# A change to a kernel

A Trainium2 kernel in raw Bass for eight cores. Each change is traced through the code before it is run; then its result is given, and at the end why.

## The inputs

From the reference program:

~~~python
kernel_name = 'mk_hybrid_d2_jaxref_1024_d737d4'
~~~

The reference program's inputs, by name, type and shape, before any split over the cores:

~~~text
L0_attn_a_x: float32 [8, 2048, 1024]
L0_attn_a_W_qkv: float32 [3072, 1024]
L0_attn_a_W_out: float32 [1024, 1024]
L0_attn_a_b_out: float32 [1024]
L0_attn_b_W_q: float32 [1024, 1024]
L0_attn_b_W_k: float32 [1024, 1024]
L0_attn_b_W_v: float32 [1024, 1024]
L0_attn_b_W_o: float32 [1024, 1024]
L0_attn_b_k_lod1: float32 [64, 2048]
L0_attn_b_v_lod1: float32 [64, 2048]
L0_attn_b_k_lod2: float32 [64, 2048]
L0_attn_b_v_lod2: float32 [64, 2048]
L0_ffn_w12: float32 [8, 2048, 1024]
L0_ffn_w3: float32 [8, 1024, 1024]
L0_ffn_shared_w1: float32 [4096, 1024]
L0_ffn_shared_w2: float32 [4096, 1024]
L0_ffn_shared_w3: float32 [1024, 4096]
L0_ffn_router_w: float32 [8, 1024]
L0_ffn_expert_bias: float32 [8]
L1_attn_a_W_DQ: float32 [1024, 32]
L1_attn_a_b_DQ: float32 [32]
L1_attn_a_W_UQ: float32 [32, 1024]
L1_attn_a_b_UQ: float32 [1024]
L1_attn_a_W_DKV: float32 [1024, 32]
L1_attn_a_b_DKV: float32 [32]
L1_attn_a_W_UK: float32 [32, 1024]
L1_attn_a_b_UK: float32 [1024]
L1_attn_a_W_UV: float32 [32, 1024]
L1_attn_a_b_UV: float32 [1024]
L1_attn_a_W_QR: float32 [32, 256]
L1_attn_a_b_QR: float32 [256]
L1_attn_a_W_KR: float32 [1024, 32]
L1_attn_a_b_KR: float32 [32]
L1_attn_a_W_O: float32 [1024, 1024]
L1_attn_a_b_O: float32 [1024]
L1_attn_b_Wq_w: float32 [1024, 1024]
L1_attn_b_Wq_b: float32 [1024]
L1_attn_b_Wk_w: float32 [1024, 1024]
L1_attn_b_Wk_b: float32 [1024]
L1_attn_b_Wv_w: float32 [1024, 1024]
L1_attn_b_Wv_b: float32 [1024]
L1_attn_b_Wo_w: float32 [1024, 1024]
L1_attn_b_Wo_b: float32 [1024]
L1_ffn_ln_gamma: float32 [1024]
L1_ffn_ln_beta: float32 [1024]
L1_ffn_mu: float32 [1024, 16, 16]
L1_ffn_scale: float32 [1]
L1_ffn_w1: float32 [16, 1024, 256]
L1_ffn_b1: float32 [16, 256]
L1_ffn_w2: float32 [16, 256, 1024]
L1_ffn_b2: float32 [16, 1024]
~~~

## The kernel

This version passes the check below. Parts that the changes do not touch are left out, as marked.

~~~python
# ... lines 1 to 6 stand in the diff
F32 = mybir.dt.float32
BF16 = mybir.dt.bfloat16
AF = mybir.ActivationFunctionType
ALU = mybir.AluOpType
AX = mybir.AxisListType
BF = ml_dtypes.bfloat16
D = 1024
N = 2048
NT = N // 128
DC = D // 128
NBIG = 80.0
BAND_OFF = 2048
STEP_OFF = 2432
ENGINES = ("tensor", "vector", "scalar", "gpsimd", "sync")
ALL_STEPS = ("l0a", "moe", "l0b", "moe", "l1a", "smoe", "l1b", "smoe")
def _f(a):
    return np.ascontiguousarray(np.asarray(a), dtype=np.float32)
def prep_weights(I):
    W = {}
    wqkv = np.asarray(I["L0_attn_a_W_qkv"])
    wr = wqkv.reshape(16, 3, 64, 1024)
    W["l0a_wqkvT"] = _f(np.concatenate([wr[:, 0].reshape(1024, 1024),
# ... lines 29 to 35 stand in the diff
    sw2 = np.asarray(I["L0_ffn_shared_w2"])
    sw3 = np.asarray(I["L0_ffn_shared_w3"])
    w12T = [np.ascontiguousarray(w12[e].T) for e in range(8)]
# ... lines 39 to 74 left out
    W["l1b_bq_col"] = _f(np.asarray(I["L1_attn_b_Wq_b"]).reshape(8, 128).T)
    W["l1b_wkT"] = _f(np.asarray(I["L1_attn_b_Wk_w"]).T)
    W["l1b_bk_col"] = _f(np.asarray(I["L1_attn_b_Wk_b"]).reshape(8, 128).T)
# ... lines 78 to 84 stand in the diff
    W["sm_scale"] = _f(np.asarray(I["L1_ffn_scale"]).reshape(1, 1))
    W["sm_w1"] = _f(I["L1_ffn_w1"])
    W["sm_b1"] = _f(np.asarray(I["L1_ffn_b1"]).reshape(16, 1, 256))
# ... lines 88 to 118 left out
    dqk = u - BAND_OFF - r
    W["mask_band"] = ((dqk >= 0) & (dqk <= 511)).astype(BF)
    u2 = np.arange(4992)[None, :]
# ... lines 122 to 160 stand in the diff
        return self._emit("vector", fn, "dve", wait)
    def s(self, fn, wait=None):
        return self._emit("scalar", fn, "act", wait)
    def g(self, fn, wait=None):
        return self._emit("gpsimd", fn, "gp", wait)
    def dma(self, fn, wait=None, q="sync", sem=None):
        return self._emit(q, fn, sem or ("Dsy" if q == "sync" else "Dgp"), wait)
    def dwait(self, tok, eng=None):
        s, cc = tok
        eng = eng or ("sync" if s == "Dsy" else "gpsimd")
        self._emit(eng, None, None, [tok])
    def mmgroup(self, entries):
        last = None
        nn = len(entries)
# ... lines 175 to 187 stand in the diff
        self.flush(self.blk)
    def flush(self, blk):
        for en in ENGINES:
            items = self.q[en]
            if not items:
# ... lines 193 to 207 stand in the diff
def _sbt(nc, name, shape, dt):
    _UNIQ[0] += 1
    return nc.sbuf_tensor(f"{name}_{_UNIQ[0]}", shape, dt)
def _pst(nc, name, shape, dt):
    _UNIQ[0] += 1
    return nc.psum_tensor(f"{name}_{_UNIQ[0]}", shape, dt)
def make_ctx(nc, es, p, W, io_names):
    c = Ctx()
    c.nc, c.es, c.p, c.W = nc, es, p, W
    c.hbm = {}
    for name, arr in W.items():
        dt = BF16 if arr.dtype == BF else F32
        c.hbm[name] = nc.dram_tensor(name, list(arr.shape), dt, kind="ExternalInput").ap()
    for name, shape, kind in io_names:
        c.hbm[name] = nc.dram_tensor(name, shape, F32, kind=kind).ap()
    sb = lambda nm, sh, dt=F32: es.enter_context(_sbt(nc, "S_" + nm, sh, dt))
    c.sb = sb
    c.xT = [sb(f"xT{i}", [128, N]) for i in range(DC)]
# ... lines 226 to 244 stand in the diff
def load_slab(c, hbm_name, dst_tiles, row0, nrows, col0, cols, idx0=None, dcol0=0):
    p = c.p
    tok = None
    for i in range(nrows // 128):
        src = c.hbm[hbm_name]
        if idx0 is not None:
            src = src[idx0]
        tok = p.dma(lambda e, i=i, src=src: e.dma_start(
            out=dst_tiles[i][:, dcol0:dcol0 + cols],
            in_=src[row0 + 128 * i:row0 + 128 * (i + 1), col0:col0 + cols]), q="gpsimd")
    return tok
def load_small(c, hbm_name, dst_ap):
    return c.p.dma(lambda e, dst_ap=dst_ap: e.dma_start(out=dst_ap, in_=c.hbm[hbm_name]))
def emit_ln2(c, src, out, gcol=None, bcol=None):
    p, nc = c.p, c.nc
    src_bf = (src is c.yT)
    with scope(c) as _oses:
        row2 = _oses.enter_context(_sbt(nc, "lnrow2", [1, 2048], F32))
        row3 = _oses.enter_context(_sbt(nc, "lnrow3", [1, 2048], F32))
        _emit_ln2_body(c, src, out, gcol, bcol, row2, row3)
def _emit_ln2_body(c, src, out, gcol, bcol, row2, row3):
    p, nc = c.p, c.nc
    src_bf = (src is c.yT)
    with scope(c) as ses:
        E = ses.enter_context
# ... lines 270 to 278 left out
        for i in range(DC):
            b = i % 2
            if src_bf:
                mt = src[i]
                cp = None
            else:
                mt = mirc[b]
                cp = p.s(lambda e, i=i, b=b: e.activation(mirc[b][:], src[i][:], AF.Copy),
# ... lines 287 to 290 left out
            for nb in range(4):
                sl = slice(512 * nb, 512 * (nb + 1))
                p.t(lambda e, mt=mt, sl=sl, i=i: e.matmul(
                    ps_sum[:, sl], c.ones_col_bf[:], mt[:, sl],
                    start=(i == 0), stop=(i == DC - 1)), wait=[cp])
                last = p.t(lambda e, b=b, sl=sl, i=i: e.matmul(
                    ps_sq[:, sl], c.ones_col_bf[:], sqc[b][:, sl],
                    start=(i == 0), stop=(i == DC - 1)), wait=[sq])
# ... lines 299 to 313 left out
    with scope(c) as ses:
        E = ses.enter_context
# ... lines 316 to 320 left out
        for row, dst in ((row2, repR), (row3, repMR)):
# ... lines 322 to 329 left out
        for i in range(DC):
            st = src[i]
            dv = p.v(lambda e, st=st: e.tensor_mul(tscr[:], st[:], repR[:]))
            if gcol is None:
                p.g(lambda e, i=i: e.tensor_sub(out[i][:], tscr[:], repMR[:]), wait=[dv])
                p.bar(("vector", "gpsimd"))
            else:
                gv = p.g(lambda e: e.tensor_sub(uscr[:], tscr[:], repMR[:]), wait=[dv])
                p.v(lambda e, i=i: e.tensor_scalar(out[i][:], uscr[:],
                                                   gcol[:, i:i + 1], bcol[:, i:i + 1],
# ... lines 340 to 354 stand in the diff
        E = ses.enter_context
        sqb = E(_sbt(nc, "nb_sq", [128, N], BF16))
        r1 = E(_sbt(nc, "nb_r1", [1, 2], F32))
        psn = E(_pst(nc, "nb_ps", [1, N], F32))
        pb = E(_pst(nc, "nb_pb", [128, 2], F32))
        lastmm = None
        for j, tiles in enumerate((qtiles, ktiles)):
            ntl = len(tiles)
            for t, tl in enumerate(tiles):
                pp = tl.shape[0]
                sq = p.s(lambda e, tl=tl, pp=pp: e.activation(sqb[0:pp, :], tl[:],
                                                              AF.Square), wait=[lastmm])
                for nb in range(4):
                    sl = slice(512 * nb, 512 * (nb + 1))
                    lastmm = p.t(lambda e, pp=pp, sl=sl, t=t, ntl=ntl: e.matmul(
                        psn[:, sl], c.ones_col_bf[0:pp, 0:1], sqb[0:pp, sl],
                        start=(t == 0), stop=(t == ntl - 1)), wait=[sq])
            p.bar(("tensor", "vector"))
            p.v(lambda e, j=j: e.tensor_reduce(r1[:, j:j + 1], psn[:], AX.X, ALU.max))
            p.bar(("tensor", "vector"))
        p.v(lambda e: e.tensor_mul(r1[:, 0:1], r1[:, 0:1], r1[:, 1:2]))
        p.bar(("vector", "scalar"))
        p.s(lambda e: e.activation(r1[:, 0:1], r1[:, 0:1], AF.Ln))
        p.bar(("vector", "scalar"))
        p.s(lambda e: e.activation(r1[:, 0:1], r1[:, 0:1], AF.Exp, scale=0.5))
        p.bar(("vector", "scalar"))
        p.v(lambda e: e.tensor_scalar(r1[:, 0:1], r1[:, 0:1], 2.0, None, ALU.add))
        p.bar(("vector",))
        p.v(lambda e: e.tensor_scalar(r1[:, 1:2], r1[:, 0:1], NBIG, None, ALU.add))
        p.bar(("tensor", "vector"))
        for j in range(2):
            p.t(lambda e, j=j: e.matmul(pb[:, j:j + 1], c.ones_row[0:1, 0:128],
                                        r1[:, j:j + 1], start=True, stop=True))
# ... lines 388 to 592 stand in the diff
        E = ses.enter_context
        gatesT = E(_sbt(nc, "mgT", [8, N], BF16))
        grep = E(_sbt(nc, "mgrep", [128, N], F32))
        xe = [E(_sbt(nc, f"mxe{i}", [128, N], BF16)) for i in range(DC)]
        wsl = [E(_sbt(nc, f"mw{i}", [128, 512], BF16)) for i in range(DC)]
# ... lines 598 to 608 left out
        tok = load_small(c, "sel8", sel8[:])
        tok = load_slab(c, "moe_routerT", rsl, 0, D, 0, 8)
        tok2 = load_small(c, "moe_ebias_row", erow[:])
        p.dwait(tok)
        p.dwait(tok2)
        p.barall()
        with scope(c) as rses:
            rps = rses.enter_context(_pst(nc, "mrp", [128, 8], F32))
# ... lines 617 to 648 left out
        for ex in range(12):
# ... lines 650 to 662 left out
            for i in range(DC):
                tokw3 = p.dma(lambda e, i=i, ex=ex: e.dma_start(
                    out=w3sl[i][:], in_=c.hbm["moe_w3T"][ex, 128 * i:128 * (i + 1), :]),
                    q="gpsimd", sem="Dgw")
            with scope(c) as ases:
# ... lines 668 to 676 left out
                for ch in range(9):
                    if ch < 8:
                        tok = None
                        for i in range(DC):
                            tok = p.dma(lambda e, i=i, ch=ch, ex=ex: e.dma_start(
# ... lines 682 to 684 left out
                                q="gpsimd", sem=("Dga" if ch % 2 == 0 else "Dgb"),
                                wait=([slab_rd.get(ch - 2)] if i == 0 else None))
# ... lines 687 to 691 left out
                    for nb in range(4):
# ... lines 693 to 707 left out
                        sv = p.s(lambda e, b=b: e.activation(silu[:], pa1[b][:],
                                                             AF.Silu),
                                 wait=[l1, a2rd.get(j - 1)])
# ... lines 711 to 744 left out
def emit_outproj(c, wo_name, ao, rows0, nrows, with_bias_row=None, add_y=False):
# ... lines 746 to 748 left out
        E = ses.enter_context
        wos = [E(_sbt(nc, f"opw{i}", [128, D], BF16)) for i in range(nch)]
        brow = E(_sbt(nc, "opbr", [1, D], F32))
        tok = None
# ... lines 753 to 761 left out
        pps = [E(_pst(nc, f"opp{i}", [128, 512], F32)) for i in range(2)]
        done = {}
# ... lines 764 to 784 left out
def emit_l0b(c):
    p, nc = c.p, c.nc
    SC = 1.0 / 8.0
    HG, gd = 4, 256
    with scope(c) as ses:
        E = ses.enter_context
# ... lines 791 to 794 left out
        ao = [E(_sbt(nc, f"bo{i}", [128, N], BF16)) for i in range(2)]
        va = [E(_sbt(nc, f"bv{i}", [128, HG * 65], BF16)) for i in range(NT)]
        pt = [E(_sbt(nc, f"bp{i}", [128, 512], BF16)) for i in range(2)]
        wsl = [E(_sbt(nc, f"bw{i}", [128, gd], BF16)) for i in range(DC)]
# ... lines 799 to 805 left out
        mstep = sin2
# ... lines 807 to 810 left out
        tok = load_small(c, "ebig2", eb2[:])
# ... lines 812 to 1055 left out
    src = c.hbm[hbm_name]
    if idx0 is not None:
        src = src[idx0]
    return c.p.dma(lambda e, src=src, dst_ap=dst_ap: e.dma_start(out=dst_ap, in_=src),
                   q="gpsimd")
def emit_l1a(c):
    p, nc = c.p, c.nc
    SC = float(1.0 / np.sqrt(160.0))
    HG = 2
    with scope(c) as ses:
        E = ses.enter_context
# ... lines 1067 to 1085 left out
        tok = load_cast(c, "l1a_wqr", wqr[0:32, :])
# ... lines 1087 to 1240 left out
def emit_smoe(c):
    p, nc = c.p, c.nc
    with scope(c) as ses:
        E = ses.enter_context
        gcol = E(_sbt(nc, "sgc", [128, 8], F32))
        bcol = E(_sbt(nc, "sbc", [128, 8], F32))
        sscal = E(_sbt(nc, "ssc", [1, 1], F32))
        tok = load_small(c, "sm_gamma_col", gcol[:])
        tok = load_small(c, "sm_beta_col", bcol[:])
        tok = load_small(c, "sm_scale", sscal[:])
        p.dwait(tok)
        p.barall()
        emit_ln2(c, c.yT, c.yT, gcol=gcol, bcol=bcol)
# ... lines 1254 to 1265 left out
        tok = load_slab(c, "sm_mu", musb, 0, D, 0, 256)
# ... lines 1267 to 1455 left out
        with scope(c) as eses:
# ... lines 1457 to 1467 left out
            for ex in range(16):
# ... lines 1469 to 1475 left out
                p.dwait(tok2)
# ... lines 1477 to 1522 left out
        with scope(c) as oses:
            pps = [oses.enter_context(_pst(nc, f"sop{i}", [128, 512], F32))
                   for i in range(2)]
            done = {}
            for j in range(DC * 4):
                dc, nb = j // 4, j % 4
# ... lines 1529 to 1536 left out
                done[j] = p.v(lambda e, dc=dc, sl=sl, b=b: e.tensor_add(
                    c.xT[dc][:, sl], c.xT[dc][:, sl], pps[b][:]), wait=[last])
        p.barall()
# ... lines 1540 to 1555 stand in the diff
    elif stp == "l0b":
        emit_ln2(c, c.xT, c.yT)
        emit_l0b(c)
    elif stp == "l1a":
        emit_ln2(c, c.xT, c.yT)
        emit_l1a(c)
    elif stp == "smoe":
# ... lines 1563 to 1570 stand in the diff
            c.p.v(lambda e, i=i: e.tensor_copy(c.xT[i][:], c.yT[i][:]))
        c.p.barall()
        c.p.seal()
    else:
        raise ValueError(stp)
def build_program(W, steps):
    nc = bass.Bass("TRN2", target_bir_lowering=False)
    with ExitStack() as es:
# ... lines 1579 to 1583 left out
        tok = None
# ... lines 1585 to 1587 left out
        p.dwait(tok)
        p.barall()
        p.seal()
        for stp in steps:
            emit_step(c, stp)
        tok = None
        for i in range(DC):
            tok = p.dma(lambda e, i=i: e.dma_start(
                out=c.hbm["xout"][128 * i:128 * (i + 1), :], in_=c.xT[i][:]),
                wait=[("dve", p.cnt.get("dve", 0)), ("act", p.cnt.get("act", 0))])
        p.dwait(tok)
        p.seal()
    return nc
def kernel(**inputs):
    _ = (inputs["L0_attn_b_v_lod1"], inputs["L0_attn_b_k_lod2"],
         inputs["L0_attn_b_v_lod2"])
    W = prep_weights(inputs)
# ... lines 1605 to 1615 left out
~~~

## The check

Each version is built for the chip and then run in the instruction-level simulator with its race detector on. The run must end, and the outputs must be finite and agree with the reference within bounds. A version can fail by a data race, a semaphore race, a deadlock, NaN or inf, wrong values, a read of memory that it has not written, or a refusal by the build. The simulator fills memory that was never written with NaN and refuses most reads of bytes that still belong to an earlier tile.

## Change 1, to the kernel above

~~~diff
--- before.py
+++ after.py
@@ -1,6 +1,6 @@
 import numpy as np
 import ml_dtypes
-from contextlib import ExitStack
+from contextlib import ExitStack, contextmanager
 import concourse.bass as bass
 import concourse.mybir as mybir
 from concourse.bass_utils import run_bass_kernel_spmd
@@ -29,7 +29,7 @@
                                         wr[:, 1].reshape(1024, 1024),
                                         wr[:, 2].reshape(1024, 1024)], 0).T)
     W["l0a_woutT"] = _f(np.asarray(I["L0_attn_a_W_out"]).T)
-    W["l0a_bout_row"] = _f(np.asarray(I["L0_attn_a_b_out"]).reshape(1, 1024))
+    W["l0a_bout_col"] = _f(np.asarray(I["L0_attn_a_b_out"]).reshape(8, 128).T)
     w12 = np.asarray(I["L0_ffn_w12"])
     w3 = np.asarray(I["L0_ffn_w3"])
     sw1 = np.asarray(I["L0_ffn_shared_w1"])
@@ -78,7 +78,7 @@
     W["l1b_wvT"] = _f(np.asarray(I["L1_attn_b_Wv_w"]).T)
     W["l1b_bv_row"] = _f(np.asarray(I["L1_attn_b_Wv_b"]).reshape(1, 1024))
     W["l1b_woT"] = _f(np.asarray(I["L1_attn_b_Wo_w"]).T)
-    W["l1b_bo_row"] = _f(np.asarray(I["L1_attn_b_Wo_b"]).reshape(1, 1024))
+    W["l1b_bo_col"] = _f(np.asarray(I["L1_attn_b_Wo_b"]).reshape(8, 128).T)
     W["sm_mu"] = _f(np.asarray(I["L1_ffn_mu"]).reshape(1024, 256))
     W["sm_gamma_col"] = _f(np.asarray(I["L1_ffn_ln_gamma"]).reshape(8, 128).T)
     W["sm_beta_col"] = _f(np.asarray(I["L1_ffn_ln_beta"]).reshape(8, 128).T)
@@ -122,39 +122,53 @@
     W["mask_step"] = ((u2 - STEP_OFF - r) >= 0).astype(BF)
     return W
 class P:
+    ENG = {"tensor": "pe", "vector": "dve", "scalar": "act", "gpsimd": "gp"}
+    CHAIN = {"vector": "dve", "scalar": "act", "gpsimd": "gp"}
     def __init__(self, nc, es):
         self.nc = nc
         self.es = es
         self.q = {e: [] for e in ENGINES}
         self.sems = {}
         self.cnt = {}
+        self.passed = {e: {} for e in ENGINES}
     def sem(self, name):
         if name not in self.sems:
             self.sems[name] = self.es.enter_context(self.nc.semaphore(name))
             self.cnt[name] = 0
         return self.sems[name]
-    CHAIN = {"vector": "dve", "scalar": "act", "gpsimd": "gp"}
+    def put(self, eng, fn, inc, wait):
+        w = []
+        for it in wait:
+            if it is None:
+                continue
+            self.sem(it[0])
+            if self.passed[eng].get(it[0], 0) >= it[1]:
+                continue
+            self.passed[eng][it[0]] = it[1]
+            w = [x for x in w if x[0] != it[0]] + [it]
+        tok = None
+        if inc:
+            self.sem(inc)
+            self.cnt[inc] += 16 if inc.startswith("D") else 1
+            tok = (inc, self.cnt[inc])
+        self.q[eng].append((fn, inc, w))
+        return tok
+    def mm(self, fn, wait=(), inc=True):
+        return self.put("tensor", fn, "pe" if inc else None, wait)
+    def ve(self, fn, wait=()):
+        return self.put("vector", fn, "dve", wait)
+    def sc(self, fn, wait=()):
+        return self.put("scalar", fn, "act", wait)
+    def po(self, fn, wait=()):
+        return self.put("gpsimd", fn, "gp", wait)
     def _emit(self, eng, fn, inc, wait):
         w = []
         ch = self.CHAIN.get(eng)
         if ch is not None and fn is not None and inc == ch:
             prev = self.cnt.get(ch, 0)
             if prev > 0:
-                self.sem(ch)
                 w.append((ch, prev))
-        for it in (wait or []):
-            if it is None:
-                continue
-            s, cc = it
-            self.sem(s)
-            w.append((s, cc))
-        newc = None
-        if inc:
-            self.sem(inc)
-            self.cnt[inc] += 16 if inc.startswith("D") else 1
-            newc = self.cnt[inc]
-        self.q[eng].append((fn, inc, w))
-        return (inc, newc) if inc else None
+        return self.put(eng, fn, inc, w + list(wait or []))
     def t(self, fn, wait=None):
         return self._emit("tensor", fn, "pe", wait)
     def v(self, fn, wait=None):
@@ -175,13 +189,17 @@
         for i, (fn, w) in enumerate(entries):
             last = self.t(lambda e, fn=fn, i=i: fn(e, i == 0, i == nn - 1), wait=w)
         return last
+    def group(self, fns, wait=()):
+        nn = len(fns)
+        tok = None
+        for i, fn in enumerate(fns):
+            tok = self.mm(lambda e, fn=fn, i=i: fn(e, i == 0, i == nn - 1),
+                          wait if i == 0 else (), inc=(i == nn - 1))
+        return tok
     def bar(self, engines=("tensor", "vector", "scalar", "gpsimd")):
-        waits = [(s, cc) for s, cc in self.cnt.items()
-                 if cc > 0 and not s.startswith("bar_")]
-        for s, _ in waits:
-            self.sem(s)
+        waits = [(s, cc) for s, cc in self.cnt.items() if cc > 0]
         for en in engines:
-            self.q[en].append((None, None, list(waits)))
+            self.put(en, None, None, waits)
     def barall(self):
         self.bar(ENGINES)
     def seal(self):
@@ -193,15 +211,26 @@
                 continue
             def runner(e, items=items):
                 for fn, inc, waits in items:
-                    for s, cc in waits:
+                    ahead = waits if fn is None else waits[:-1]
+                    for s, cc in ahead:
                         e.wait_ge(self.sems[s], cc)
-                    if fn is not None:
-                        ins = fn(e)
-                        if inc is not None:
-                            ins.then_inc(self.sems[inc],
-                                         16 if inc.startswith("D") else 1)
+                    if fn is None:
+                        continue
+                    ins = fn(e)
+                    if waits:
+                        ins._wait_ge(self.sems[waits[-1][0]], waits[-1][1])
+                    if inc is not None:
+                        ins.then_inc(self.sems[inc], 16 if inc.startswith("D") else 1)
             getattr(blk, en)(runner)
             self.q[en] = []
+@contextmanager
+def scope(c):
+    es = ExitStack()
+    try:
+        yield es
+    finally:
+        c.p.seal()
+        es.close()
 class Ctx:
     pass
 _UNIQ = [0]
@@ -226,19 +255,30 @@
     c.yT = [sb(f"yT{i}", [128, N], BF16) for i in range(DC)]
     c.ident = sb("ident", [128, 128], BF16)
     c.ones_col_bf = sb("ones_col_bf", [128, 1], BF16)
-    c.ones_row = sb("ones_row", [1, 2048])
     c.ones_row_bf = sb("ones_row_bf", [1, 128], BF16)
-    c.row1 = sb("row1", [1, 2048])
+    c.ones_bf = sb("ones_bf", [128, 128], BF16)
+    c.tri = sb("tri", [128, 128], BF16)
     c.negb = sb("negb", [128, 2])
-    c.srec = sb("srec", [128, 1024])
-    c.epscol = sb("epscol", [1, 1])
+    c.epscol = sb("epscol", [128, 1])
     return c
+@contextmanager
+def old_rows(c):
+    with scope(c) as es:
+        c.ones_row = es.enter_context(_sbt(c.nc, "ones_row", [1, 2048], F32))
+        c.row1 = es.enter_context(_sbt(c.nc, "row1", [1, 2048], F32))
+        c.srec = es.enter_context(_sbt(c.nc, "srec", [128, 1024], F32))
+        tok = c.p.dma(lambda e: e.dma_start(out=c.ones_row[:], in_=c.hbm["ones_row"]))
+        c.p.dwait(tok)
+        c.p.barall()
+        yield
 def load_consts(c):
     p = c.p
     p.v(lambda e: e.memset(c.epscol[:], 1e-5))
-    tok = None
+    p.v(lambda e: e.memset(c.ones_bf[:], 1.0))
+    tok = p.dma(lambda e: e.dma_start(
+        out=c.tri[:], in_=c.hbm["mask_step"][:, STEP_OFF:STEP_OFF + 128]))
     for nm, dst in (("ident_bf", c.ident), ("ones_col_bf", c.ones_col_bf),
-                    ("ones_row", c.ones_row), ("ones_row_bf", c.ones_row_bf)):
+                    ("ones_row_bf", c.ones_row_bf)):
         tok = p.dma(lambda e, nm=nm, dst=dst: e.dma_start(out=dst[:], in_=c.hbm[nm]))
     p.dwait(tok)
     p.barall()
@@ -340,15 +380,6 @@
                                                    ALU.mult, ALU.add), wait=[gv])
                 p.bar(("vector", "gpsimd", "scalar"))
     p.barall()
-from contextlib import contextmanager
-@contextmanager
-def scope(c):
-    es = ExitStack()
-    try:
-        yield es
-    finally:
-        c.p.seal()
-        es.close()
 def emit_negB(c, qtiles, ktiles, dh_total):
     p, nc = c.p, c.nc
     with scope(c) as ses:
@@ -388,205 +419,347 @@
         p.bar(("tensor", "vector"))
         p.v(lambda e: e.tensor_scalar_mul(c.negb[:], pb[:], -1.0))
     p.barall()
-def emit_attn_std(c, cfg):
+class Bank:
+    def __init__(self, ap):
+        self.ap = ap
+        self.free = []
+def ln_bufs(c, E):
+    L = Ctx()
+    L.xb = [E(_sbt(c.nc, f"nxb{i}", [128, 512], BF16)) for i in range(4)]
+    L.sq = [E(_sbt(c.nc, f"nsq{i}", [128, 512], BF16)) for i in range(4)]
+    L.xm = [E(_sbt(c.nc, f"nxm{i}", [128, 512], F32)) for i in range(3)]
+    L.mean = E(_sbt(c.nc, "nmean", [128, 512], F32))
+    L.msq = E(_sbt(c.nc, "nmsq", [128, 512], F32))
+    L.rs = E(_sbt(c.nc, "nrs", [128, 512], F32))
+    L.xbfree = [None] * 4
+    L.sqfree = [None] * 4
+    L.xmfree = [None] * 3
+    L.meanfree = None
+    L.msqfree = None
+    L.rsfree = None
+    L.k = 0
+    L.kx = 0
+    L.done = []
+    return L
+def ln_stats(c, L, nb, bsum, bsq, xtok):
+    p = c.p
+    sl = slice(512 * nb, 512 * (nb + 1))
+    for i in range(DC):
+        r = L.k % 4
+        L.k += 1
+        cb = p.ve(lambda e, r=r, i=i: e.tensor_copy(L.xb[r][:], c.xT[i][:, sl]),
+                  [xtok, L.xbfree[r]])
+        sq = p.sc(lambda e, r=r, i=i: e.activation(L.sq[r][:], c.xT[i][:, sl], AF.Square),
+                  [xtok, L.sqfree[r]])
+        L.xbfree[r] = p.mm(lambda e, r=r, i=i: e.matmul(
+            bsum.ap, c.ones_bf[:], L.xb[r][:], start=(i == 0), stop=(i == DC - 1)),
+            [cb] + (bsum.free if i == 0 else []))
+        L.sqfree[r] = p.mm(lambda e, r=r, i=i: e.matmul(
+            bsq.ap, c.ones_bf[:], L.sq[r][:], start=(i == 0), stop=(i == DC - 1)),
+            [sq] + (bsq.free if i == 0 else []))
+        last = (L.xbfree[r], L.sqfree[r])
+    mean = p.ve(lambda e: e.tensor_scalar_mul(L.mean[:], bsum.ap, 1.0 / 1024.0),
+                [last[0], L.meanfree])
+    msq = p.sc(lambda e: e.activation(L.msq[:], bsum.ap, AF.Square, scale=1.0 / 1024.0),
+               [last[0], L.msqfree])
+    var = p.ve(lambda e: e.scalar_tensor_tensor(L.rs[:], bsq.ap, 1.0 / 1024.0, L.msq[:],
+                                                ALU.mult, ALU.subtract),
+               [last[1], msq, L.rsfree])
+    L.msqfree = var
+    bsum.free = [mean, msq]
+    bsq.free = [var]
+    ln = p.sc(lambda e: e.activation(L.rs[:], L.rs[:], AF.Ln, bias=c.epscol[:, 0:1]), [var])
+    rs = p.sc(lambda e: e.activation(L.rs[:], L.rs[:], AF.Exp, scale=-0.5), [ln])
+    return mean, rs
+def ln_norm(c, L, nb, stats, ytok):
+    p = c.p
+    mean, rs = stats
+    sl = slice(512 * nb, 512 * (nb + 1))
+    for i in range(DC):
+        r = L.kx % 3
+        L.kx += 1
+        sb = p.po(lambda e, r=r, i=i: e.tensor_sub(L.xm[r][:], c.xT[i][:, sl], L.mean[:]),
+                  [mean, L.xmfree[r]])
+        y = p.ve(lambda e, r=r, i=i: e.tensor_mul(c.yT[i][:, sl], L.xm[r][:], L.rs[:]),
+                 [sb, rs])
+        L.xmfree[r] = y
+        ytok.append(y)
+    L.meanfree = sb
+    L.rsfree = y
+    L.done = [sb, y, rs]
+def load_wide(c, name, dst, col0, cols, sem, wait=()):
+    src = c.hbm[name].rearrange("(i p) c -> p i c", p=128)
+    tok = None
+    for h in range(2):
+        tok = c.p.put("gpsimd", lambda e, h=h: e.dma_start(
+            out=dst[:, 4 * h:4 * h + 4, :], in_=src[:, 4 * h:4 * h + 4, col0:col0 + cols]),
+            sem, wait)
+    return tok
+def emit_attn(c, cfg):
     p, nc = c.p, c.nc
-    nh = cfg["nh"]
-    HG, gd = 4, 256
+    causal = cfg["causal"]
+    scale = cfg["scale"]
     with scope(c) as ses:
         E = ses.enter_context
-        qa = [E(_sbt(nc, f"aq{i}", [128, N], BF16)) for i in range(2)]
-        ka = [E(_sbt(nc, f"ak{i}", [128, N], BF16)) for i in range(2)]
-        ao = [E(_sbt(nc, f"ao{i}", [128, N], BF16)) for i in range(2)]
-        va = [E(_sbt(nc, f"avv{i}", [128, HG * 65], BF16)) for i in range(NT)]
-        pt = [E(_sbt(nc, f"apt{i}", [128, 512], BF16)) for i in range(2)]
-        wsl = [E(_sbt(nc, f"awr{i}", [128, gd], BF16)) for i in range(DC)]
-        wos = [E(_sbt(nc, f"awo{i}", [128, D], BF16)) for i in range(2)]
-        brow = E(_sbt(nc, "abrow", [1, D], F32))
-        bvrow = E(_sbt(nc, "abvrow", [1, D], F32))
-        bqcol = E(_sbt(nc, "abqcol", [128, 8], F32))
-        bkcol = E(_sbt(nc, "abkcol", [128, 8], F32))
-        mstep = E(_sbt(nc, "amstep", [128, 4992], BF16)) if cfg["causal"] else None
-        tok = None
-        if cfg["causal"]:
-            tok = load_small(c, "mask_step", mstep[:])
-        if cfg.get("bout_row"):
-            tok = load_small(c, cfg["bout_row"], brow[:])
-        if cfg.get("bv_row"):
-            tok = load_small(c, cfg["bv_row"], bvrow[:])
-        if cfg.get("bq_col"):
-            tok = load_small(c, cfg["bq_col"], bqcol[:])
-            tok = load_small(c, cfg["bk_col"], bkcol[:])
-        if tok is not None:
-            p.dwait(tok)
-        for i in range(NT):
-            p.v(lambda e, i=i: e.memset(
-                va[i][:].rearrange("p (h x) -> p h x", x=65)[:, :, 64:65], 1.0))
-        p.barall()
-        for g in range(nh // HG):
-            for kind in ("q", "k"):
-                dst = qa if kind == "q" else ka
-                sc = cfg["scale"] if kind == "q" else 1.0
-                bcol = None
-                if cfg.get("b" + kind + "_col"):
-                    bcol = bqcol if kind == "q" else bkcol
-                tok = load_slab(c, cfg["w" + kind], wsl, 0, D,
-                                cfg[kind + "off"] + gd * g, gd)
-                p.dwait(tok)
-                p.barall()
-                with scope(c) as ps_es:
-                    pps = [ps_es.enter_context(_pst(nc, f"aqp{i}", [128, 512], F32))
-                           for i in range(2)]
-                    done = {}
-                    for j in range(2 * 4):
-                        oc, nb = j // 4, j % 4
-                        b = j % 2
+        vt = E(_sbt(nc, "avt", [128, NT, 1024], BF16))
+        kt_ = [E(_sbt(nc, f"akt{i}", [128, N], BF16)) for i in range(2)]
+        wqk = [[E(_sbt(nc, f"awqk{i}{j}", [128, DC, 128], BF16)) for j in range(2)]
+               for i in range(2)]
+        wvo = E(_sbt(nc, "awvo", [128, DC, 1024], BF16))
+        bcols = E(_sbt(nc, "abc", [128, 24], F32))
+        bvrep = E(_sbt(nc, "abv", [128, 1024], F32)) if cfg.get("bv_row") else None
+        nb_sq = E(_sbt(nc, "anbs", [128, 512], BF16))
+        nb_mx = E(_sbt(nc, "anbm", [128, 8], F32))
+        nb_t = E(_sbt(nc, "anbt", [128, 8], F32))
+        nbias = [E(_sbt(nc, f"anb{i}", [128, 1], F32)) for i in range(2)]
+        qa = [E(_sbt(nc, f"aqa{i}", [128, N], BF16)) for i in range(4)]
+        ps = E(_pst(nc, "aps", [128, 8 * 512], F32))
+        bank = [Bank(ps[:, 512 * i:512 * (i + 1)]) for i in range(8)]
+        wv_t = []
+        for h in range(2):
+            wv_t.append(p.put("gpsimd", lambda e, h=h: e.dma_start(
+                out=wvo[:, :, 512 * h:512 * h + 512],
+                in_=c.hbm[cfg["wv"]].rearrange("(i p) c -> p i c", p=128)[
+                    :, :, cfg["voff"] + 512 * h:cfg["voff"] + 512 * h + 512]),
+                f"Dwv{h}", ()))
+        w_t = {}
+        def load_qk(pr, wait=()):
+            w_t[pr] = [load_wide(c, cfg["w" + k], wqk[pr % 2][j], cfg[k + "off"] + 128 * pr,
+                                 128, f"Dw{k}{pr % 2}", wait) for j, k in enumerate("qk")]
+        load_qk(0)
+        load_qk(1)
+        b_t = []
+        for j, nm in enumerate(("bq_col", "bk_col", "bout_col")):
+            if cfg.get(nm):
+                b_t.append(p.dma(lambda e, j=j, nm=nm: e.dma_start(
+                    out=bcols[:, 8 * j:8 * j + 8], in_=c.hbm[cfg[nm]])))
+        if bvrep is not None:
+            b_t.append(p.dma(lambda e: e.dma_start(
+                out=bvrep[:], in_=c.hbm[cfg["bv_row"]].broadcast_to([128, 1024]))))
+        b_t = b_t[-1:]
+        ytok = {}
+        v_t = {}
+        qk_t = {}
+        rot = [0]
+        proj_banks = [bank[i] for i in (0, 1, 2, 3)]
+        def nxt(banks):
+            rot[0] += 1
+            return banks[rot[0] % len(banks)]
+        def v_tile(nt, b, h):
+            yt = ytok[nt // 4]
+            tok = p.group([lambda e, st, sp, i=i: e.matmul(
+                b.ap, c.yT[i][:, 128 * nt:128 * (nt + 1)],
+                wvo[:, i, 512 * h:512 * h + 512], start=st, stop=sp) for i in range(DC)],
+                b.free + [yt[-1], wv_t[h]])
+            dst = vt[:, nt, 512 * h:512 * h + 512]
+            if bvrep is None:
+                ev = p.ve(lambda e: e.tensor_copy(dst, b.ap), [tok])
+            else:
+                ev = p.ve(lambda e: e.tensor_tensor(
+                    dst, b.ap, bvrep[:, 512 * h:512 * h + 512], ALU.add), [tok] + b_t)
+            b.free = [ev]
+            v_t[nt] = ev
+            return tok
+        def qk_block(pr, j, nb, b, wait=()):
+            sl = slice(512 * nb, 512 * (nb + 1))
+            w = wqk[pr % 2][j]
+            for i in range(DC):
+                tok = p.mm(lambda e, i=i: e.matmul(
+                    b.ap, w[:, i, :], c.yT[i][:, sl], start=(i == 0), stop=(i == DC - 1)),
+                    b.free + [ytok[nb][-1], w_t[pr][j]] if i == 0 else (), inc=(i == DC - 1))
+                if i < DC - 1:
+                    yield
+            dst = qa[pr] if j == 0 else kt_[pr % 2]
+            s = scale if j == 0 else 1.0
+            if cfg.get("bq_col"):
+                ev = p.ve(lambda e: e.tensor_scalar(
+                    dst[:, sl], b.ap, bcols[:, 8 * j + pr:8 * j + pr + 1], s,
+                    ALU.add, ALU.mult), [tok] + b_t + list(wait))
+            else:
+                ev = p.ve(lambda e: e.tensor_scalar_mul(dst[:, sl], b.ap, s),
+                          [tok] + list(wait))
+            b.free = [ev]
+            qk_t[(pr, j, nb)] = ev
+            qk_t[(pr, "mm")] = tok
+            yield
+        nb_free = [None]
+        nb_tok = {}
+        exp_last = {}
+        def norm_bound(pr, banks):
+            mx = []
+            for j in range(2):
+                for nb in range(4):
+                    sl = slice(512 * nb, 512 * (nb + 1))
+                    src = qa[pr] if j == 0 else kt_[pr % 2]
+                    sq = p.ve(lambda e, src=src, sl=sl: e.tensor_mul(
+                        nb_sq[:], src[:, sl], src[:, sl]), [qk_t[(pr, j, nb)], nb_free[0]])
+                    b = nxt(banks)
+                    nb_free[0] = p.mm(lambda e, b=b: e.matmul(
+                        b.ap, c.ones_bf[:], nb_sq[:], start=True, stop=True), b.free + [sq])
+                    m = p.ve(lambda e, b=b, col=4 * j + nb: e.tensor_reduce(
+                        nb_mx[:, col:col + 1], b.ap, AX.X, ALU.max), [nb_free[0]])
+                    b.free = [m]
+                    yield
+            m1 = p.ve(lambda e: e.tensor_reduce(nb_t[:, 0:1], nb_mx[:, 0:4], AX.X, ALU.max), [m])
+            m2 = p.ve(lambda e: e.tensor_reduce(nb_t[:, 1:2], nb_mx[:, 4:8], AX.X, ALU.max), [m])
+            m3 = p.ve(lambda e: e.tensor_mul(nb_t[:, 2:3], nb_t[:, 0:1], nb_t[:, 1:2]), [m2])
+            l1 = p.sc(lambda e: e.activation(nb_t[:, 3:4], nb_t[:, 2:3], AF.Ln), [m3])
+            l2 = p.sc(lambda e: e.activation(nb_t[:, 4:5], nb_t[:, 3:4], AF.Exp, scale=0.5),
+                      [l1])
+            nb_tok[pr] = p.ve(lambda e: e.tensor_scalar(
+                nbias[pr % 2][:], nb_t[:, 4:5], -1.0, -2.0, ALU.mult, ALU.add),
+                [l2, exp_last.get(pr - 2)])
+            yield
+        with scope(c) as les:
+            L = ln_bufs(c, les.enter_context)
+            st = {}
+            for nb in range(5):
+                if nb < 4:
+                    st[nb] = ln_stats(c, L, nb, bank[4 + 2 * (nb % 2)], bank[5 + 2 * (nb % 2)],
+                                      None)
+                    ytok[nb] = []
+                    ln_norm(c, L, nb, st[nb], ytok[nb])
+                if nb > 0:
+                    for nt in range(4 * nb - 4, 4 * nb):
+                        for h in range(2):
+                            tok = v_tile(nt, nxt(proj_banks), h)
+                    for j in range(2):
+                        for _ in qk_block(0, j, nb - 1, nxt(proj_banks)):
+                            pass
+            if cfg["add_y"]:
+                for nb in range(4):
+                    for i in range(DC):
                         sl = slice(512 * nb, 512 * (nb + 1))
-                        ents = []
-                        for i in range(DC):
-                            ents.append((
-                                lambda e, st, sp, i=i, oc=oc, sl=sl, b=b: e.matmul(
-                                    pps[b][:], wsl[i][:, 128 * oc:128 * (oc + 1)],
-                                    c.yT[i][:, sl], start=st, stop=sp),
-                                [done.get(j - 2)] if i == 0 else None))
-                        last = p.mmgroup(ents)
-                        colj = (2 * g + oc)
-                        if bcol is not None:
-                            done[j] = p.v(lambda e, oc=oc, sl=sl, b=b, colj=colj, dst=dst,
-                                          sc=sc, bcol=bcol: e.tensor_scalar(
-                                dst[oc][:, sl], pps[b][:], bcol[:, colj:colj + 1], sc,
-                                ALU.add, ALU.mult), wait=[last])
-                        else:
-                            done[j] = p.s(lambda e, oc=oc, sl=sl, b=b, dst=dst,
-                                          sc=sc: e.activation(
-                                dst[oc][:, sl], pps[b][:], AF.Copy, scale=sc), wait=[last])
-                p.barall()
-            tok = load_slab(c, cfg["wv"], wsl, 0, D, cfg["voff"] + gd * g, gd)
-            p.dwait(tok)
-            p.barall()
-            with scope(c) as vses:
-                vps = [vses.enter_context(_pst(nc, f"avp{i}", [128, 256], F32))
-                       for i in range(2)]
-                vdone = {}
-                for nt in range(NT):
-                    b = nt % 2
-                    ents = []
-                    for i in range(DC):
-                        ents.append((
-                            lambda e, st, sp, i=i, nt=nt, b=b: e.matmul(
-                                vps[b][:], c.yT[i][:, 128 * nt:128 * (nt + 1)],
-                                wsl[i][:, 0:256], start=st, stop=sp),
-                            [vdone.get(nt - 2)] if i == 0 else None))
-                    if cfg.get("bv_row"):
-                        ents.append((
-                            lambda e, st, sp, b=b, g=g: e.matmul(
-                                vps[b][:], c.ones_row[0:1, 0:128],
-                                bvrow[0:1, gd * g:gd * (g + 1)], start=st, stop=sp), None))
-                    last = p.mmgroup(ents)
-                    vdone[nt] = p.v(lambda e, nt=nt, b=b: e.tensor_copy(
-                        va[nt][:].rearrange("p (h x) -> p h x", x=65)[:, :, 0:64],
-                        vps[b][:].rearrange("p (h x) -> p h x", x=64)), wait=[last])
-            p.barall()
-            emit_negB(c, qa, ka, 64)
-            with scope(c) as hses:
-                sps = [hses.enter_context(_pst(nc, f"asp{i}", [128, 512], F32))
-                       for i in range(2)]
-                opsq = [hses.enter_context(_pst(nc, f"aop{i}", [65, 512], F32))
-                        for i in range(2)]
-                rpsq = [hses.enter_context(_pst(nc, f"arp{i}", [64, 512], F32))
-                        for i in range(2)]
-                expd = {}
-                mld = {}
-                rpd = {}
-                cpd2 = {}
-                for hh in range(HG):
-                    ti, ro = (hh * 64) // 128, (hh * 64) % 128
-                    for qb in range(4):
-                        jq = hh * 4 + qb
-                        o = jq % 2
-                        ops = opsq[o]
-                        rps = rpsq[o]
-                        qsl = slice(512 * qb, 512 * (qb + 1))
-                        kts = [kt for kt in range(NT)
-                               if (not cfg["causal"]) or 128 * kt <= 512 * qb + 511]
-                        avd = {}
-                        for idx, kt in enumerate(kts):
-                            b = idx % 2
-                            mm = p.t(lambda e, kt=kt, b=b, ti=ti, ro=ro, qsl=qsl: e.matmul(
-                                sps[b][:], ka[ti][ro:ro + 64, 128 * kt:128 * (kt + 1)],
-                                qa[ti][ro:ro + 64, qsl], start=True, stop=True),
-                                wait=[expd.get(idx - 2)])
-                            ex = p.s(lambda e, b=b: e.activation(
-                                pt[b][:], sps[b][:], AF.Exp, bias=c.negb[:, 0:1]),
-                                wait=[mm, avd.get(idx - 2)])
-                            expd[idx] = ex
-                            wv = [ex]
-                            if cfg["causal"] and 128 * kt + 127 > 512 * qb:
-                                u0 = STEP_OFF + 512 * qb - 128 * kt
-                                dv = p.v(lambda e, b=b, u0=u0: e.tensor_mul(
-                                    pt[b][:], pt[b][:], mstep[:, u0:u0 + 512]), wait=[ex])
-                                expd[idx] = dv
-                                wv = [dv]
-                            av = p.t(lambda e, kt=kt, b=b, hh=hh, idx=idx, ops=ops,
-                                     nn=len(kts):
-                                     e.matmul(ops[:], va[kt][:, 65 * hh:65 * hh + 65],
-                                              pt[b][:], start=(idx == 0),
-                                              stop=(idx == nn - 1)),
-                                     wait=(wv + [mld.get(jq - 2)] if idx == 0 else wv))
-                            avd[idx] = av
-                        expd = {-2: expd.get(len(kts) - 2), -1: expd.get(len(kts) - 1)}
-                        rc = p.v(lambda e, ops=ops, o=o: e.reciprocal(
-                            c.row1[0:1, 512 * o:512 * o + 512], ops[64:65, :]),
-                                 wait=[avd[len(kts) - 1], rpd.get(jq - 2)])
-                        rp = p.t(lambda e, rps=rps, o=o: e.matmul(
-                            rps[:], c.ones_row[0:1, 0:64],
-                            c.row1[0:1, 512 * o:512 * o + 512],
-                            start=True, stop=True),
-                                 wait=[rc, cpd2.get(jq - 2)])
-                        rpd[jq] = rp
-                        cp = p.v(lambda e, rps=rps, o=o: e.tensor_copy(
-                            c.srec[0:64, 512 * o:512 * o + 512], rps[:]),
-                                 wait=[rp, mld.get(jq - 2)])
-                        cpd2[jq] = cp
-                        mld[jq] = p.v(lambda e, ti=ti, ro=ro, qsl=qsl, ops=ops, o=o:
-                                      e.tensor_mul(ao[ti][ro:ro + 64, qsl], ops[0:64, :],
-                                                   c.srec[0:64, 512 * o:512 * o + 512]),
-                                      wait=[cp])
-            p.barall()
-            tok = None
-            for i in range(2):
-                tok = p.dma(lambda e, i=i, g=g: e.dma_start(
-                    out=wos[i][:], in_=c.hbm[cfg["wo"]][gd * g + 128 * i:
-                                                        gd * g + 128 * (i + 1), :]),
-                    q="gpsimd")
-            p.dwait(tok)
-            p.barall()
-            with scope(c) as oses:
-                pps = [oses.enter_context(_pst(nc, f"apo{i}", [128, 512], F32))
-                       for i in range(2)]
-                done = {}
-                for j in range(DC * 4):
-                    oc, nb = j // 4, j % 4
-                    b = j % 2
-                    sl = slice(512 * nb, 512 * (nb + 1))
-                    ents = []
-                    for i in range(2):
-                        ents.append((
-                            lambda e, st, sp, i=i, oc=oc, sl=sl, b=b: e.matmul(
-                                pps[b][:], wos[i][:, 128 * oc:128 * (oc + 1)],
-                                ao[i][:, sl], start=st, stop=sp),
-                            [done.get(j - 2)] if i == 0 else None))
-                    if g == 0 and cfg.get("bout_row"):
-                        ents.append((lambda e, st, sp, oc=oc, b=b: e.matmul(
-                            pps[b][:], brow[0:1, 128 * oc:128 * (oc + 1)],
-                            c.ones_row[0:1, 0:512], start=st, stop=sp), None))
-                    if g == 0 and cfg.get("add_y"):
-                        ents.append((lambda e, st, sp, oc=oc, sl=sl, b=b: e.matmul(
-                            pps[b][:], c.ident[:], c.yT[oc][:, sl], start=st, stop=sp),
-                            None))
-                    last = p.mmgroup(ents)
-                    done[j] = p.v(lambda e, oc=oc, sl=sl, b=b: e.tensor_add(
-                        c.xT[oc][:, sl], c.xT[oc][:, sl], pps[b][:]), wait=[last])
-            p.barall()
+                        L.done.append(p.po(lambda e, i=i, sl=sl: e.tensor_add(
+                            c.xT[i][:, sl], c.xT[i][:, sl], c.yT[i][:, sl]),
+                            [ytok[nb][i]]))
+            ln_done = list(L.done)
+            wv_last = tok
+        xadd = ln_done[-1:] if cfg["add_y"] else []
+        pt = [E(_sbt(nc, f"apt{i}", [128, 2, 512], BF16)) for i in range(3)]
+        o_sb = E(_sbt(nc, "aosb", [128, 512], F32))
+        s_sb = E(_sbt(nc, "assb", [128, 512], F32))
+        qa += [E(_sbt(nc, f"aqb{i}", [128, N], BF16)) for i in range(4)]
+        sps = [ps[:, 1024 * i:1024 * (i + 1)].rearrange("p (h x) -> p h x", h=2)
+               for i in range(2)]
+        s_free = [bank[0].free + bank[1].free, bank[2].free + bank[3].free]
+        ob, sb_ = bank[4], bank[5]
+        fb = [bank[6], bank[7]]
+        for _ in norm_bound(0, fb):
+            pass
+        wo_t = p.put("gpsimd", lambda e: e.dma_start(
+            out=wvo[:, 0:4, :], in_=c.hbm[cfg["wo"]].rearrange("(i p) c -> p i c", p=128)[:, 0:4, :]),
+            "Dwo", [wv_last])
+        wo_t = p.put("gpsimd", lambda e: e.dma_start(
+            out=wvo[:, 4:8, :], in_=c.hbm[cfg["wo"]].rearrange("(i p) c -> p i c", p=128)[:, 4:8, :]),
+            "Dwo", [wv_last])
+        ao_t = {}
+        def outproj(qb):
+            sl = slice(512 * qb, 512 * (qb + 1))
+            for oc in range(DC):
+                b = nxt(fb)
+                for i in range(DC):
+                    tok = p.mm(lambda e, i=i, oc=oc, b=b: e.matmul(
+                        b.ap, wvo[:, i, 128 * oc:128 * (oc + 1)], qa[i][:, sl],
+                        start=(i == 0), stop=(i == DC - 1)),
+                        b.free + [ao_t[(7, qb)], wo_t] if i == 0 else (), inc=(i == DC - 1))
+                    if i < DC - 1:
+                        yield
+                b.free = [p.ve(lambda e, oc=oc, b=b: e.scalar_tensor_tensor(
+                    c.xT[oc][:, sl], b.ap, bcols[:, 16 + oc:17 + oc], c.xT[oc][:, sl],
+                    ALU.add, ALU.add), [tok] + b_t + xadd)]
+                yield
+        def next_pair(pr, kfree):
+            for j in range(2):
+                for nb in range(4):
+                    yield from qk_block(pr, j, nb, nxt(fb),
+                                        ln_done + ([kfree] if j == 1 else []))
+            if pr + 1 < 8:
+                load_qk(pr + 1, [qk_t[(pr - 1, "mm")]])
+            yield from norm_bound(pr, fb)
+        steps = []
+        for pr in range(8):
+            for qb in range(4):
+                kts = list(range(4 * qb + 4)) if causal else list(range(NT))
+                for idx, kt in enumerate(kts):
+                    steps.append((pr, qb, kt, idx == 0, idx == len(kts) - 1))
+        per_pair = len(steps) // 8
+        fill = []
+        def run_fill(n):
+            while n > 0 and fill:
+                try:
+                    next(fill[0])
+                    n -= 1
+                except StopIteration:
+                    fill.pop(0)
+        exps = {}
+        avs = {}
+        s_last = {}
+        fin = [None, None]
+        def lo(qb, kt):
+            return max(0, 128 * (kt - 4 * qb)) if causal else 0
+        def av_step(t):
+            pr, qb, kt, first, last = steps[t]
+            q0 = lo(qb, kt)
+            pb = pt[t % 3]
+            w = [exps[t], v_t[15]] + (ob.free if first else [])
+            for h in range(2):
+                col = 128 * pr + 64 * h
+                p.mm(lambda e, h=h, col=col: e.matmul(
+                    ob.ap[64 * h:64 * h + 64, q0:512], vt[:, kt, col:col + 64],
+                    pb[:, h, q0:512], start=first, stop=last), w, inc=False)
+                w = ()
+            w = sb_.free if first else ()
+            for h in range(2):
+                tok = p.mm(lambda e, h=h: e.matmul(
+                    sb_.ap[64 * h:64 * h + 64, q0:512], c.ones_bf[:, 0:64],
+                    pb[:, h, q0:512], start=first, stop=last), w, inc=(h == 1))
+                w = ()
+            avs[t] = tok
+            if last:
+                sl = slice(512 * qb, 512 * (qb + 1))
+                c1 = p.ve(lambda e: e.tensor_copy(o_sb[:], ob.ap), [tok, fin[0]] + ln_done)
+                c2 = p.ve(lambda e: e.tensor_copy(s_sb[:], sb_.ap), [tok])
+                ob.free, sb_.free = [c1], [c2]
+                rc = p.ve(lambda e: e.reciprocal(s_sb[:], s_sb[:]), [c2])
+                fin[0] = ao_t[(pr, qb)] = p.ve(lambda e: e.tensor_mul(
+                    qa[pr][:, sl], o_sb[:], s_sb[:]), [rc])
+                if pr == 7:
+                    fill.append(outproj(qb))
+        def score_step(t):
+            pr, qb, kt, first, last = steps[t]
+            if t % per_pair == 0 and pr < 7:
+                fill.append(next_pair(pr + 1, s_last.get(pr - 1)))
+            q0 = lo(qb, kt)
+            sb2 = sps[t % 2]
+            w = s_free[t % 2] + [qk_t[(pr, 0, qb)], qk_t[(pr, 1, kt // 4)]]
+            for h in range(2):
+                ro = 64 * h
+                tok = p.mm(lambda e, h=h, ro=ro: e.matmul(
+                    sb2[:, h, q0:512], kt_[pr % 2][ro:ro + 64, 128 * kt:128 * (kt + 1)],
+                    qa[pr][ro:ro + 64, 512 * qb + q0:512 * (qb + 1)],
+                    start=True, stop=True), w, inc=(h == 1))
+                w = ()
+            s_last[pr] = tok
+            pb = pt[t % 3]
+            ex = p.sc(lambda e: e.activation(
+                pb[:, :, q0:512], sb2[:, :, q0:512], AF.Exp, bias=nbias[pr % 2][:, 0:1]),
+                [tok, nb_tok[pr], avs.get(t - 3)] + ln_done)
+            s_free[t % 2] = [ex]
+            exp_last[pr] = ex
+            if causal and kt >= 4 * qb:
+                ex = p.ve(lambda e: e.tensor_mul(
+                    pb[:, :, q0:q0 + 128], pb[:, :, q0:q0 + 128],
+                    c.tri[:].unsqueeze(1).broadcast_to([128, 2, 128])), [ex])
+            exps[t] = ex
+        for t in range(len(steps)):
+            score_step(t)
+            run_fill(2 if steps[t][0] < 7 else 3)
+            if t > 0:
+                av_step(t - 1)
+        av_step(len(steps) - 1)
+        run_fill(10 ** 6)
+        p.barall()
 def emit_moe(c):
     p, nc = c.p, c.nc
     with scope(c) as ses:
@@ -1540,16 +1713,24 @@
 L0A_CFG = dict(nh=16, scale=1.0 / 32.0, causal=False,
                wq="l0a_wqkvT", wk="l0a_wqkvT", wv="l0a_wqkvT",
                qoff=0, koff=1024, voff=2048,
-               wo="l0a_woutT", bout_row="l0a_bout_row", add_y=True)
+               wo="l0a_woutT", bout_col="l0a_bout_col", add_y=True)
 L1B_CFG = dict(nh=16, scale=1.0 / 32.0, causal=True,
                wq="l1b_wqT", wk="l1b_wkT", wv="l1b_wvT",
                qoff=0, koff=0, voff=0,
                bq_col="l1b_bq_col", bk_col="l1b_bk_col", bv_row="l1b_bv_row",
-               wo="l1b_woT", bout_row="l1b_bo_row", add_y=False)
+               wo="l1b_woT", bout_col="l1b_bo_col", add_y=False)
 def emit_step(c, stp):
     if stp == "l0a":
-        emit_ln2(c, c.xT, c.yT)
-        emit_attn_std(c, L0A_CFG)
+        emit_attn(c, L0A_CFG)
+        return
+    if stp == "l1b":
+        emit_attn(c, L1B_CFG)
+        return
+    with old_rows(c):
+        emit_old(c, stp)
+def emit_old(c, stp):
+    if stp == "l0a":
+        emit_attn(c, L0A_CFG)
     elif stp == "moe":
         emit_ln2(c, c.xT, c.yT)
         emit_moe(c)
@@ -1563,8 +1744,7 @@
         emit_ln2(c, c.xT, c.yT)
         emit_smoe(c)
     elif stp == "l1b":
-        emit_ln2(c, c.xT, c.yT)
-        emit_attn_std(c, L1B_CFG)
+        emit_attn(c, L1B_CFG)
     elif stp == "lntest":
         emit_ln2(c, c.xT, c.yT)
         for i in range(DC):
~~~

### Trace

1. The diff, hunk by hunk.
- Import: `contextmanager` moves to the top, and `scope` moves above `Ctx`.
- Weights: `l0a_bout_col` and `l1b_bo_col` are [128, 8]; the row forms go.
- `P`: `put` drops waits already in `passed`. `mm/ve/sc/po` have no self-chain. `group` increments only on its last matmul, and `bar` uses `put`.
- `flush`: the last wait is attached to the instruction.
- Context: `ones_row`, `row1` and `srec` move to `old_rows`. `ones_bf` and `tri` are new, and `epscol` grows to 128 partitions.
- Attention: `emit_attn` replaces `emit_attn_std`, with one eight-bank PSUM tensor, resident V, eight `qa` tiles, `Dwv*`, `Dwq*`, `Dwk*` and `Dwo`.
- Dispatch: `l0a` and `l1b` call `emit_attn`; the rest run under `old_rows`.

2. `put`. Suspicion: can a dropped wait lose an order? `passed[eng]` is raised only when that engine's list receives a wait of the same or a greater value. Counters only increase and each list runs in order. With waits (pe,5) then (pe,7) in one list, `[x for x in w if x[0] != it[0]] + [it]` keeps 7, which covers 5. Old methods still add their own chain token through `_emit`. Closed.

3. New names. `ones_bf` is memset and `tri` is loaded from `mask_step` columns 2432 to 2559 in `load_consts`, before `p.barall()`. With u2-2432-r >= 0, `tri` is 1 where query >= key. `ones_row` is DMA-loaded and waited for in `old_rows` before `yield`. `row1` and `srec` are scratch. `bcols[:, 16:24]` comes from `bout_col`, the third name in the enumeration, in both configs; columns 0 to 15 are read only where `bq_col` exists. Closed.

4. LN, nb=0: sums go to bank 4 and squares to bank 5; nb=1 uses 6 and 7; nb=2 returns to 4 with `bsum.free=[mean,msq]`. The ring `xb` has four slots, each guarded by its matmul token. `L.rs` is rewritten only after `rsfree`, the last multiply, and `L.mean` only after `meanfree`, the last Pool subtraction. Ln waits for `var`, and Exp waits for `ln`. The Pool operands are all SBUF.
One point remains: `mean` (VectorE) and `msq` (ScalarE) both read `bsum.ap` and both wait only for `last[0]`. The Trainium skill's page "PSUM — Partial Sum Buffer" says that two engines on one bank and quadrant at once raise a collision, reads against reads included. Nothing orders this pair, so on hardware it is a possible conflict. Whether the simulator's detector treats two reads so is not settled by the printed code. This stands as a possible B.

5. V and Q/K. In the LN scope the projections rotate over banks 0 to 3, apart from LN's banks 4 to 7. `group` waits for `b.free`, `ytok[nb][-1]` and `wv_t[h]`. The last `ytok` covers all eight multiplies, since each VectorE write finishes before a later one's token in this strict FIFO. V tile nt=15 gives `v_t[15]`, the last V evacuation, on which every AV waits. Closed.

6. Norm bound. `nb_sq` is reused after `nb_free`; `m1` and `m2` wait for the final `m`; `m3` waits for `m2`; Ln, Exp and the bias form a waited chain. `nbias[pr%2]` is overwritten only after `exp_last.get(pr-2)`. The bound is the square root of the product of the largest squared norms of q and k, each over both heads, which is at least the product of either head's norms, so exponents stay non-positive. Closed.

7. Score ring. At t=0 scores go to banks 0 and 1; t=1 uses 2 and 3; t=2 waits for the exponent of t=0. `pt` has three slots, and slot 0 at t=3 waits for `avs[0]`, already emitted when `score_step(3)` runs, since `av_step(1)` precedes it. The two K=64 row tiles write separate banks. In AV the two heads write partitions 0-63 and 64-127, which are different quadrants, so both `start=first` clears are independent. For causal qb=0, kt=0 gives q0=0, so the first write is full width; kt=3 gives q0=384 and adds to existing columns. Closed.

8. Output reuse. `qa[pr][:, sl]` is overwritten after `rc`, which follows a PE token issued after every score of that query block. `kt_[pr%2]` is refilled after `s_last.get(pr-2)` in effect: at pr the call is `next_pair(pr+1, s_last.get(pr-1))`. `load_qk(pr+1)` waits for the projection of pr-1, the user of that slot. For pair 7 the fill order puts `outproj` after its `ao_t`. The `wvo` reload waits for `wv_last`; that value is the last V group's token. Closed.

9. SBUF bytes per partition, persistent: `xT` 8×8192=65536, `yT` 8×4096=32768; `ident`, `ones_row_bf`, `ones_bf`, `tri` 4×256=1024; `ones_col_bf` 2, `negb` 8, `epscol` 4. Total 99342.

10. `emit_attn` for L1B, first part: `vt` 16×1024×2=32768; `kt_` 8192; `wqk` 4×2048=8192; `wvo` 16384; `bcols` 96; `bvrep` 4096; `nb_sq` 1024; `nb_mx` 32; `nb_t` 32; `nbias` 8; `qa` 4×4096=16384. Sum 87208; running total 186550. The LN scope adds 4096+4096+6144+3×2048=20480, total 207030, and then closes.

11. After LN, still in `ses`: `pt` 3×2048=6144; `o_sb` 2048; `s_sb` 2048; four further `qa` 16384. Sum 26624, total 213174. Suspicion: does it fit? The skill's SBUF page gives 224 KiB active less 16 KiB of DMA-descriptor scratch, which is 212992 bytes. The L1B total is 182 bytes above, before any padding of the small tensors. The loads here go through the gpsimd queue, which needs that scratch. L0A has no `bvrep`: 213174-4096=209078, which fits. No printed line frees anything between `bvrep` and the second `qa` group, since all enter `ses`. PSUM is exactly 8×2048=16384 bytes, which fits.

12. Weighing. The synchronisation closes except the two unordered PSUM reads of `bsum`, a possible conflict met only at run time. The space excess of the `l1b` step arises on every schedule and at build. It depends on the limit being the full 208 KiB figure, which the page marks as approximate. The forecast is that the allocation of the last `aqb` tile in `l1b` is refused.

Verdict before the run: the build refuses it (chance of passing: 30 in 100).

### Result

The version was refused by the build.

~~~text
AssertionError: ran out of SBUF while allocating tensor aqb3_874 (dt.bfloat16[128, 2048]); need 4096B, have 3616B (base=225728, top=229344)
  line 1786, in kernel: nc = build_program(W, list(ALL_STEPS))
  line 1772, in build_program: emit_step(c, stp)
  line 1727, in emit_step: emit_attn(c, L1B_CFG)
  line 642, in emit_attn: qa += [E(_sbt(nc, f"aqb{i}", [128, N], BF16)) for i in range(4)]
~~~

## Trying a fix

Step 11 found this: `aqb3` is the last of its eight `qa` tiles in `l1b`. It needs 4096 bytes and has 3616, so 480 are missing. Only `v_tile` reads the 4096-byte `bvrep`, inside the LN scope; allocating and loading it there frees enough without shrinking any tile.

~~~diff
--- before.py
+++ after.py
@@ -508,5 +508,4 @@
         wvo = E(_sbt(nc, "awvo", [128, DC, 1024], BF16))
         bcols = E(_sbt(nc, "abc", [128, 24], F32))
-        bvrep = E(_sbt(nc, "abv", [128, 1024], F32)) if cfg.get("bv_row") else None
         nb_sq = E(_sbt(nc, "anbs", [128, 512], BF16))
         nb_mx = E(_sbt(nc, "anbm", [128, 8], F32))
@@ -534,8 +533,4 @@
                 b_t.append(p.dma(lambda e, j=j, nm=nm: e.dma_start(
                     out=bcols[:, 8 * j:8 * j + 8], in_=c.hbm[cfg[nm]])))
-        if bvrep is not None:
-            b_t.append(p.dma(lambda e: e.dma_start(
-                out=bvrep[:], in_=c.hbm[cfg["bv_row"]].broadcast_to([128, 1024]))))
-        b_t = b_t[-1:]
         ytok = {}
         v_t = {}
@@ -612,4 +607,10 @@
             yield
         with scope(c) as les:
+            bvrep = None
+            if cfg.get("bv_row"):
+                bvrep = les.enter_context(_sbt(nc, "abv", [128, 1024], F32))
+                b_t.append(p.dma(lambda e: e.dma_start(
+                    out=bvrep[:], in_=c.hbm[cfg["bv_row"]].broadcast_to([128, 1024]))))
+            b_t = b_t[-1:]
             L = ln_bufs(c, les.enter_context)
             st = {}
~~~

The second phase drops by 4096 bytes, so `aqb3` should end at 225728, 3616 below the top; the LN phase keeps its total. The new risk is reuse of `bvrep` bytes by `pt`. Its first exponents wait for `nb_tok[0]`, a VectorE count after every V evacuation, which orders that reuse. The larger risk is a run-time fault that the refusal hid, such as the unordered reads of `bsum`. Chance of passing: 72 in 100.

The patched version failed with a data race.

~~~text
PsumBankConflict: PSUM bank conflict (core 0): Activation READ(aps_42) and the earlier DVE READ(aps_42) both use PSUM bank 4, partitions 0-31, and nothing orders them: the earlier instruction is DVE instruction #11 and engine Activation is only synchronized with DVE instructions through #10. Two engines may not access one 2048-byte PSUM bank within the same 32-partition quadrant at the same time, reads included and whether or not their bytes overlap (here partitions 0-127 on DVE and 0-127 on Activation): the bank is one single-ported RAM per partition and the hardware does not arbitrate. On trn2 the NEFF runs to completion and NRT reports TRAINIUM_NC_ERROR_TYPE_PSUM_COLLISION (NRT_EXEC_COMPLETED_WITH_ERR, code 1004), a colliding read can return corrupted data and a colliding Activation or DVE write is mostly dropped; measured for every pairing of a PE write, an Activation read or write and a DVE read or write in one block, clean across quadrants and across banks. Order the two with a semaphore wait, or put them on different banks. (neuron-cc's scheduler fences such pairs, in a pass c
~~~

### A second try, on top of the first

The first try's cause was right: the build now completes, and a fault that the refusal hid shows. The message, cut at its end, names an Activation read and DVE instruction #11, both reading `aps_42` in bank 4. `load_consts` issues two VectorE memsets and the first `ln_stats` eight copies, so #11 is likely `mean`. Both `mean` and `msq` read `bsum.ap` after `last[0]`, and ScalarE's order on VectorE reaches only #10 through the matmuls that consumed the copies. Step 4 left this pair open. The lines of `msq` set it off. The repair must order the two reads: `msq` has to wait for `mean`. This needs no extra buffer, and `var` already waits for `msq`. Other evacuations read each bank with one engine between PE writes guarded by `free`.

~~~diff
--- before.py
+++ after.py
@@ -462,5 +462,5 @@
                 [last[0], L.meanfree])
     msq = p.sc(lambda e: e.activation(L.msq[:], bsum.ap, AF.Square, scale=1.0 / 1024.0),
-               [last[0], L.msqfree])
+               [last[0], mean, L.msqfree])
     var = p.ve(lambda e: e.scalar_tensor_tensor(L.rs[:], bsq.ap, 1.0 / 1024.0, L.msq[:],
                                                 ALU.mult, ALU.subtract),
~~~

`mean` depends on nothing that `msq` produces in the same block, so the added wait closes no cycle, and it puts ScalarE's read of `bsum.ap` after VectorE's in all four blocks. Space is unchanged at the 3616 bytes left. What remains is a fault further on, in the score ring, the `bvrep` bytes reused by `pt`, or the values of a step never yet run; each closes on the printed code. Chance of passing: 68 in 100.

The patched version passed the check.

The pass confirms that `msq` waiting for `mean` cures the PSUM conflict and that moving `bvrep` into `les` cures the shortage; the patched version was not run on a chip. The added wait is the order needed. It gives up the overlap of the two reads of `bsum.ap`, and makes `last[0]` redundant in the list of `msq`. The first try alone failed with the race; the wait alone was not run, but it frees no SBUF, so it would leave the shortage. That `mean` is instruction #11 is counted from printed lines, and assumes that the left-out lines of `build_program` issue nothing on VectorE before it.

## Why change 1 failed

The limit that decides the build is the room left in a partition, given by the message; the Trainium skill's SBUF page supports the scratch below it. The old `emit_attn_std` held two query tiles for four heads, not eight for the whole step. The hidden second fault has its own rule, in the skill's PSUM page and the run: two engines on one bank and quadrant need an order, reads included.

On a chip. The build refuses this version, so no program exists and nothing reaches a chip.

The trace in hindsight. The forecast was right, and step 11 decided it. Its "which is 212992 bytes" is right as arithmetic on the page's figures, but is above the allocator's limit, about 212,800: the top alone takes off 32 B, as 229344 less 16384 gives 212960, if the scratch is the full 16 KiB. Its 182 B excess, that 32 B and a further 266 B make the reported 480 B; the printed lines do not itemise the 266 B, of which padding of the small tensors is likely a part. Its "The loads here go through the gpsimd queue" is false for the `bcols` and `bvrep` loads, which use the `p.dma` default `q="sync"`. Its "No printed line frees anything between `bvrep` and the second `qa` group, since all enter `ses`" is also false as written: the LN tiles enter `les` and are freed there, as step 10 says, and the sum stands because it leaves them out. Step 4's suspicion about `bsum.ap` was right: once the build passed, the first try's run reported that pair. Its "both wait only for `last[0]`" is false as written, since the lists also hold `L.meanfree` and `L.msqfree`, though neither orders the pair.

To carry over. When a rewrite keeps many tiles resident, add up the bytes per partition at each allocation peak, for every configuration, with the DMA scratch and small-tensor padding included. Check which optional tile outlives its last reader. A refusal by the build can hide a run-time fault: order any two engines that touch one PSUM bank and quadrant, two reads included.
